# Sharing the straight-block pair sums between GpSimd and the Vector engine, with deferred reductions

A Trainium2 kernel in raw Bass, reviewed for correctness before it was run.

## The reference

~~~python
import numpy as np
import jax
import jax.numpy as jnp
def _softmax(x, axis=-1):
    return jax.nn.softmax(x, axis=axis)
def _gelu(x):
    return jax.nn.gelu(x, approximate=True)
def _silu(x):
    return jax.nn.silu(x)
def _sigmoid(x):
    return jax.nn.sigmoid(x)
def _layernorm(x, axis=-1, eps=1e-05):
    m = jnp.mean(x, axis=axis, keepdims=True)
    v = jnp.var(x, axis=axis, keepdims=True)
    return (x - m) / jnp.sqrt(v + eps)
def _scatter_add(tgt, idx, src, axis=0):
    return tgt.at[idx].add(src)
def _segment_sum(src, seg, n):
    return jax.ops.segment_sum(src, seg, n)
kernel_name = 'mk_dlrm_tower_d1_rec_r8_303dd6'
def setup_inputs(seed: int=0):
    np.random.seed(seed)
    _w = jnp.asarray
    def _rec_inputs():
        import jax
        import jax.numpy as jnp
        _tk = jax.random.key(seed)
        dense_ctx = jax.random.normal(jax.random.fold_in(_tk, 190), (1024, 16), jnp.float32)
        ids = jnp.stack([jax.random.randint(jax.random.fold_in(_tk, 200 + f), (1024,), 0, v, jnp.int32) for f, v in enumerate([12500, 125000, 1000, 12500, 12500, 125000, 12500, 125000, 1000, 1000, 1000, 1000, 1250, 1000, 1250, 12500, 1250, 1000, 12500, 1250, 12500, 12500, 1250, 1000, 1250, 1250, 1000, 1000, 1000, 1000, 1000, 1000])], axis=1)
        tbl_0 = 0.05 * jax.random.normal(jax.random.fold_in(_tk, 500 + 0), (12500, 64), jnp.float32)
        tbl_1 = 0.05 * jax.random.normal(jax.random.fold_in(_tk, 500 + 1), (125000, 64), jnp.float32)
        tbl_2 = 0.05 * jax.random.normal(jax.random.fold_in(_tk, 500 + 2), (1000, 64), jnp.float32)
        tbl_3 = 0.05 * jax.random.normal(jax.random.fold_in(_tk, 500 + 3), (12500, 64), jnp.float32)
        tbl_4 = 0.05 * jax.random.normal(jax.random.fold_in(_tk, 500 + 4), (12500, 64), jnp.float32)
        tbl_5 = 0.05 * jax.random.normal(jax.random.fold_in(_tk, 500 + 5), (125000, 64), jnp.float32)
        tbl_6 = 0.05 * jax.random.normal(jax.random.fold_in(_tk, 500 + 6), (12500, 64), jnp.float32)
        tbl_7 = 0.05 * jax.random.normal(jax.random.fold_in(_tk, 500 + 7), (125000, 64), jnp.float32)
        tbl_8 = 0.05 * jax.random.normal(jax.random.fold_in(_tk, 500 + 8), (1000, 64), jnp.float32)
        tbl_9 = 0.05 * jax.random.normal(jax.random.fold_in(_tk, 500 + 9), (1000, 64), jnp.float32)
        tbl_10 = 0.05 * jax.random.normal(jax.random.fold_in(_tk, 500 + 10), (1000, 64), jnp.float32)
        tbl_11 = 0.05 * jax.random.normal(jax.random.fold_in(_tk, 500 + 11), (1000, 64), jnp.float32)
        tbl_12 = 0.05 * jax.random.normal(jax.random.fold_in(_tk, 500 + 12), (1250, 64), jnp.float32)
        tbl_13 = 0.05 * jax.random.normal(jax.random.fold_in(_tk, 500 + 13), (1000, 64), jnp.float32)
        tbl_14 = 0.05 * jax.random.normal(jax.random.fold_in(_tk, 500 + 14), (1250, 64), jnp.float32)
        tbl_15 = 0.05 * jax.random.normal(jax.random.fold_in(_tk, 500 + 15), (12500, 64), jnp.float32)
        tbl_16 = 0.05 * jax.random.normal(jax.random.fold_in(_tk, 500 + 16), (1250, 64), jnp.float32)
        tbl_17 = 0.05 * jax.random.normal(jax.random.fold_in(_tk, 500 + 17), (1000, 64), jnp.float32)
        tbl_18 = 0.05 * jax.random.normal(jax.random.fold_in(_tk, 500 + 18), (12500, 64), jnp.float32)
        tbl_19 = 0.05 * jax.random.normal(jax.random.fold_in(_tk, 500 + 19), (1250, 64), jnp.float32)
        tbl_20 = 0.05 * jax.random.normal(jax.random.fold_in(_tk, 500 + 20), (12500, 64), jnp.float32)
        tbl_21 = 0.05 * jax.random.normal(jax.random.fold_in(_tk, 500 + 21), (12500, 64), jnp.float32)
        tbl_22 = 0.05 * jax.random.normal(jax.random.fold_in(_tk, 500 + 22), (1250, 64), jnp.float32)
        tbl_23 = 0.05 * jax.random.normal(jax.random.fold_in(_tk, 500 + 23), (1000, 64), jnp.float32)
        tbl_24 = 0.05 * jax.random.normal(jax.random.fold_in(_tk, 500 + 24), (1250, 64), jnp.float32)
        tbl_25 = 0.05 * jax.random.normal(jax.random.fold_in(_tk, 500 + 25), (1250, 64), jnp.float32)
        tbl_26 = 0.05 * jax.random.normal(jax.random.fold_in(_tk, 500 + 26), (1000, 64), jnp.float32)
        tbl_27 = 0.05 * jax.random.normal(jax.random.fold_in(_tk, 500 + 27), (1000, 64), jnp.float32)
        tbl_28 = 0.05 * jax.random.normal(jax.random.fold_in(_tk, 500 + 28), (1000, 64), jnp.float32)
        tbl_29 = 0.05 * jax.random.normal(jax.random.fold_in(_tk, 500 + 29), (1000, 64), jnp.float32)
        tbl_30 = 0.05 * jax.random.normal(jax.random.fold_in(_tk, 500 + 30), (1000, 64), jnp.float32)
        tbl_31 = 0.05 * jax.random.normal(jax.random.fold_in(_tk, 500 + 31), (1000, 64), jnp.float32)
        _rk = jax.random.fold_in(_tk, 7)
        W_top1 = 0.0441942 * jax.random.normal(jax.random.fold_in(_tk, 801), (512, 512), jnp.float32)
        W_top2 = 0.0441942 * jax.random.normal(jax.random.fold_in(_tk, 802), (512, 256), jnp.float32)
        W_top3 = 0.0625 * jax.random.normal(jax.random.fold_in(_tk, 803), (256, 1), jnp.float32)
        b_top1 = jnp.zeros((512,), jnp.float32)
        b_top2 = jnp.zeros((256,), jnp.float32)
        return (dense_ctx, ids, tbl_0, tbl_1, tbl_2, tbl_3, tbl_4, tbl_5, tbl_6, tbl_7, tbl_8, tbl_9, tbl_10, tbl_11, tbl_12, tbl_13, tbl_14, tbl_15, tbl_16, tbl_17, tbl_18, tbl_19, tbl_20, tbl_21, tbl_22, tbl_23, tbl_24, tbl_25, tbl_26, tbl_27, tbl_28, tbl_29, tbl_30, tbl_31, W_top1, b_top1, W_top2, b_top2, W_top3)
    dense_ctx, ids, tbl_0, tbl_1, tbl_2, tbl_3, tbl_4, tbl_5, tbl_6, tbl_7, tbl_8, tbl_9, tbl_10, tbl_11, tbl_12, tbl_13, tbl_14, tbl_15, tbl_16, tbl_17, tbl_18, tbl_19, tbl_20, tbl_21, tbl_22, tbl_23, tbl_24, tbl_25, tbl_26, tbl_27, tbl_28, tbl_29, tbl_30, tbl_31, W_top1, b_top1, W_top2, b_top2, W_top3 = _rec_inputs()
    def _L0_rec_setup():
        import jax, jax.numpy as jnp
        import numpy as np
        B = 256
        NUM_FIELDS = 32
        EMBED = 64
        P = NUM_FIELDS * (NUM_FIELDS - 1) // 2
        _ROW, _COL = np.triu_indices(NUM_FIELDS, k=1)
        ROW_IDX = jnp.asarray(_ROW, dtype=jnp.int32)
        COL_IDX = jnp.asarray(_COL, dtype=jnp.int32)
        key = jax.random.key(seed)
        k1, k2 = jax.random.split(key)
        emb_inputs = jax.random.normal(k1, (B, NUM_FIELDS, EMBED), dtype=jnp.float32)
        fan_in = P * EMBED
        fan_out = EMBED
        std = float(np.sqrt(2.0 / (fan_in + fan_out)))
        kernel = jax.random.normal(k2, (EMBED, P, EMBED), dtype=jnp.float32) * std
        return {'emb_inputs': emb_inputs, 'kernel': kernel}
    _L0_rec_all = _L0_rec_setup()
    _L0_rec_in = {k: v for k, v in _L0_rec_all.items() if k in ('kernel',)}
    del _L0_rec_all
    return {'dense_ctx': dense_ctx, 'ids': ids, 'tbl_0': tbl_0, 'tbl_1': tbl_1, 'tbl_2': tbl_2, 'tbl_3': tbl_3, 'tbl_4': tbl_4, 'tbl_5': tbl_5, 'tbl_6': tbl_6, 'tbl_7': tbl_7, 'tbl_8': tbl_8, 'tbl_9': tbl_9, 'tbl_10': tbl_10, 'tbl_11': tbl_11, 'tbl_12': tbl_12, 'tbl_13': tbl_13, 'tbl_14': tbl_14, 'tbl_15': tbl_15, 'tbl_16': tbl_16, 'tbl_17': tbl_17, 'tbl_18': tbl_18, 'tbl_19': tbl_19, 'tbl_20': tbl_20, 'tbl_21': tbl_21, 'tbl_22': tbl_22, 'tbl_23': tbl_23, 'tbl_24': tbl_24, 'tbl_25': tbl_25, 'tbl_26': tbl_26, 'tbl_27': tbl_27, 'tbl_28': tbl_28, 'tbl_29': tbl_29, 'tbl_30': tbl_30, 'tbl_31': tbl_31, 'W_top1': W_top1, 'b_top1': b_top1, 'W_top2': W_top2, 'b_top2': b_top2, 'W_top3': W_top3, 'L0_rec_kernel': _L0_rec_in['kernel']}
def reference(dense_ctx, ids, tbl_0, tbl_1, tbl_2, tbl_3, tbl_4, tbl_5, tbl_6, tbl_7, tbl_8, tbl_9, tbl_10, tbl_11, tbl_12, tbl_13, tbl_14, tbl_15, tbl_16, tbl_17, tbl_18, tbl_19, tbl_20, tbl_21, tbl_22, tbl_23, tbl_24, tbl_25, tbl_26, tbl_27, tbl_28, tbl_29, tbl_30, tbl_31, W_top1, b_top1, W_top2, b_top2, W_top3, L0_rec_kernel):
    import jax
    import jax.numpy as jnp
    def _L0_rec_ref(emb_inputs, kernel):
        import jax, jax.numpy as jnp
        import numpy as np
        B = 256
        NUM_FIELDS = 32
        EMBED = 64
        P = NUM_FIELDS * (NUM_FIELDS - 1) // 2
        _ROW, _COL = np.triu_indices(NUM_FIELDS, k=1)
        ROW_IDX = jnp.asarray(_ROW, dtype=jnp.int32)
        COL_IDX = jnp.asarray(_COL, dtype=jnp.int32)
        p = emb_inputs[:, ROW_IDX]
        q = emb_inputs[:, COL_IDX]
        return jnp.einsum('bne,hne,bnh->bn', p, kernel, q)
    e = jnp.stack([tbl_0[ids[:, 0]], tbl_1[ids[:, 1]], tbl_2[ids[:, 2]], tbl_3[ids[:, 3]], tbl_4[ids[:, 4]], tbl_5[ids[:, 5]], tbl_6[ids[:, 6]], tbl_7[ids[:, 7]], tbl_8[ids[:, 8]], tbl_9[ids[:, 9]], tbl_10[ids[:, 10]], tbl_11[ids[:, 11]], tbl_12[ids[:, 12]], tbl_13[ids[:, 13]], tbl_14[ids[:, 14]], tbl_15[ids[:, 15]], tbl_16[ids[:, 16]], tbl_17[ids[:, 17]], tbl_18[ids[:, 18]], tbl_19[ids[:, 19]], tbl_20[ids[:, 20]], tbl_21[ids[:, 21]], tbl_22[ids[:, 22]], tbl_23[ids[:, 23]], tbl_24[ids[:, 24]], tbl_25[ids[:, 25]], tbl_26[ids[:, 26]], tbl_27[ids[:, 27]], tbl_28[ids[:, 28]], tbl_29[ids[:, 29]], tbl_30[ids[:, 30]], tbl_31[ids[:, 31]]], axis=1)
    z = _L0_rec_ref(e, L0_rec_kernel)
    z = z.reshape(z.shape[0], -1)
    h = jnp.concatenate([z, dense_ctx], axis=1)
    h = jnp.maximum(h @ W_top1 + b_top1, 0.0)
    h = jnp.maximum(h @ W_top2 + b_top2, 0.0)
    y = h @ W_top3
    return y
_drawn_inputs = setup_inputs
def setup_inputs(seed=0):
    import zlib
    import numpy as np
    out = dict(_drawn_inputs(seed))
    spreads = {'b_top1': (0.0, 0.1), 'b_top2': (0.0, 0.1)}
    factors = {'tbl_0': 8.0,
     'tbl_1': 8.0,
     'tbl_2': 8.0,
     'tbl_3': 8.0,
     'tbl_4': 8.0,
     'tbl_5': 8.0,
     'tbl_6': 8.0,
     'tbl_7': 8.0,
     'tbl_8': 8.0,
     'tbl_9': 8.0,
     'tbl_10': 8.0,
     'tbl_11': 8.0,
     'tbl_12': 8.0,
     'tbl_13': 8.0,
     'tbl_14': 8.0,
     'tbl_15': 8.0,
     'tbl_16': 8.0,
     'tbl_17': 8.0,
     'tbl_18': 8.0,
     'tbl_19': 8.0,
     'tbl_20': 8.0,
     'tbl_21': 8.0,
     'tbl_22': 8.0,
     'tbl_23': 8.0,
     'tbl_24': 8.0,
     'tbl_25': 8.0,
     'tbl_26': 8.0,
     'tbl_27': 8.0,
     'tbl_28': 8.0,
     'tbl_29': 8.0,
     'tbl_30': 8.0,
     'tbl_31': 8.0,
     'L0_rec_kernel': 8.0}
    for name, (base, spread) in spreads.items():
        noise = np.random.default_rng([zlib.crc32(name.encode()), seed]).standard_normal(out[name].shape)
        drawn = base * np.exp(spread * noise) if base else spread * noise
        out[name] = jnp.asarray(drawn.astype(out[name].dtype))
    for name, factor in factors.items():
        out[name] = (out[name] * factor).astype(out[name].dtype)
    return out
~~~

## The kernel before

This version passed the check below.

~~~python
from contextlib import ExitStack
from dataclasses import dataclass
import numpy as np
import concourse.bass as bass
from concourse import mybir
F32 = mybir.dt.float32
I32 = mybir.dt.int32
ALU = mybir.AluOpType
ACT = mybir.ActivationFunctionType
AX_X = mybir.AxisListType.X
P = 128
FIELDS = 32
EMBED = 64
BATCH = 1024
DENSE = 16
HID1, HID2 = 512, 256
TILES = BATCH // P
PAIRS = FIELDS * (FIELDS - 1) // 2
HALVES = 2
SLOTS = 8
BANK = SLOTS * EMBED
GROUPS = 4
GROUP = FIELDS // GROUPS
GROUP_PAIRS = GROUP // 2
@dataclass(frozen=True)
class Work:
    lower: tuple
    upper: tuple
    products: tuple
    slots: int = SLOTS
    def pieces(self):
        both = [(0, *p) for p in self.lower], [(1, *p) for p in self.upper]
        return [p for k in range(2) for side in both for p in side[k:k + 1]]
def full(m, c):
    return Work(((m, 0, SLOTS),), ((m, 0, SLOTS),), ((0, SLOTS, SLOTS * c, SLOTS * c),))
def own_first(g):
    m, f = GROUP_PAIRS * g, GROUP * g
    return Work(((m + 1, 0, 3), (m + 2, 3, 4)), ((m + 1, 0, 2), (m + 2, 2, 5)),
                ((0, 2, f, f), (2, 1, f + 3, f + 4), (3, 4, f, f)), 7)
def own_last(g):
    m, f = GROUP_PAIRS * g, GROUP * g
    return Work(((m, 0, 1), (m + 3, 1, 6)), ((m + 3, 0, 7),), ((0, 1, f + 1, f + 6), (1, 6, f, f)), 7)
def plan_blocks():
    def fulls(m):
        return [full(m, c) for c in range(m // GROUP_PAIRS)]
    blocks = [
        own_first(0), own_last(0), *fulls(4), *fulls(5), *fulls(6), own_first(1), *fulls(7), own_last(1),
        *fulls(8), *fulls(9), *fulls(10), own_first(2), *fulls(11), own_last(2),
        *fulls(12), *fulls(13), *fulls(14), own_first(3), *fulls(15)[:2], own_last(3), *fulls(15)[2:]]
    order = "SSTTTSSSTSTTTSST" "TSTTSTSSSTTSSTST"
    plan = list(zip(blocks, [kind == "T" for kind in order], strict=True))
    assert all(len(b.products) == 1 for b, turned in plan if turned)
    return plan
PLAN = plan_blocks()
BLOCKS = [b for b, _ in PLAN]
TURNED = [t for _, t in PLAN]
NB = len(BLOCKS)
NT = sum(TURNED)
NS = NB - NT
K_AT = [EMBED * sum(b.slots for b in BLOCKS[:n]) for n in range(NB + 1)]
T_INDEX = [sum(TURNED[:n]) for n in range(NB)]
S_INDEX = [n - T_INDEX[n] for n in range(NB)]
STRAIGHT_AT = [n for n in range(NB) if not TURNED[n]]
TURNED_AT = [n for n in range(NB) if TURNED[n]]
FIRST_PARTS = [(0, 4), (4, 6), (6, 8), (8, 10), (10, 12), (12, 14), (14, 16)]
SECOND_PARTS = [(0, 4), (4, 8), (8, 12), (12, 16)]
PARTS = [(0, 8), (8, 12), (12, 16)]
def parts_of(t):
    return (FIRST_PARTS, SECOND_PARTS)[t] if t < 2 else PARTS
def part_of(parts, n):
    return next(p for p, (_, stop) in enumerate(parts) if max(piece[0] for piece in BLOCKS[n].lower) < stop)
LOW = SLOTS // 2
ON_DVE = 4
USLOTS = 3
SRING = 8
H0S = 3
YS = 2
TRING = 13
EMBS = 2
GATHER_AT = [
    ("u", 9), ("u", 10), ("u", 12), ("mlp", 2), ("u", 13), ("u", 14), ("u", 15), ("u", 17), ("u", 18), ("mlp", 4),
    ("u", 19), ("u", 21), ("u", 22), ("pick", 0), ("pick", 3), ("u", 24), ("u", 26), ("pick", 4), ("pick", 7),
    ("u", 28), ("u", 29), ("u", 31), ("pick", 10)]
OWN_GATHER_AT = [
    ("u", 0), ("u", 1), ("u", 3), ("pick", 15), ("u", 4), ("u", 5), ("u", 6), ("u", 8), ("mlp", 0)]
FIRST_GATHERS = {10: ("turn", 0), 12: ("u", 0), 14: ("u", 1), 16: ("turn", 1), 18: ("u", 2), 20: ("u", 3),
                 21: ("turn", 2), 22: ("u", 4), 23: ("u", 5), 24: ("u", 6), 25: ("turn", 3), 26: ("u", 7),
                 27: ("u", 8), 28: ("u", 9), 29: ("turn", 4), 30: ("u", 10), 31: ("u", 11)}
SECOND_GATHERS = [
    ("u", 12), ("u", 13), ("u", 14), ("u", 15), ("turn", 5), ("u", 16), ("u", 17), ("u", 18), ("u", 19), ("u", 20),
    ("turn", 6), ("u", 21), ("u", 22), ("u", 24), ("u", 25), ("pick", 1), ("u", 26), ("u", 27), ("pick", 5),
    ("u", 28), ("u", 29), ("u", 30), ("u", 31)]
assert len(GATHER_AT) + len(OWN_GATHER_AT) == FIELDS and len(SECOND_GATHERS) == len(GATHER_AT)
def gather_step(t, f):
    early = f < len(GATHER_AT)
    tile, step = (t - 1, GATHER_AT[f]) if early else (t, OWN_GATHER_AT[f - len(GATHER_AT)])
    return tile, step
def places(n):
    b = BLOCKS[n]
    found = []
    for half, side in enumerate((b.lower, b.upper)):
        with_k = {at + d: 2 * m + half for m, at, w in side for d in range(w)}
        other = {p[0] + d: p[2 + half] + d for p in b.products for d in range(p[1])}
        found += [(half * SLOTS + s, with_k[s], other[s]) for s in range(b.slots)]
    return found
def act_slots(n):
    return [s for s, _, _ in places(n)][:HALVES * BLOCKS[n].slots - ON_DVE]
ACT_COLUMN = [sum(len(act_slots(k)) for k in range(n) if not TURNED[k]) for n in range(NB)]
ON_ACT = sum(len(act_slots(n)) for n in range(NB) if not TURNED[n])
STRAIGHT = ON_ACT + NS * ON_DVE
S_CHUNKS = (STRAIGHT + DENSE) // P
T_CHUNKS = NT * HALVES * SLOTS // P
DIRECT_FROM = 3
PHASES_AT = {7: 0, 9: 1, 10: 2, 12: 3, 17: 4, 19: 5}
RELU_AT = {0: (10, 0), 1: (17, 0)}
PHASES = len(PHASES_AT)
DIRECT_TO = RELU_AT[1][0] + (RELU_AT[1][1] > 0)
FIRST_DIRECT = ACT_COLUMN[DIRECT_FROM]
STOP_DIRECT = ACT_COLUMN[DIRECT_TO]
LAST_STRAIGHT = max(n for n in range(NB) if not TURNED[n])
LAST_ON_ACT = BLOCKS[LAST_STRAIGHT].slots
LAST_SHARED = ACT_COLUMN[LAST_STRAIGHT] + LAST_ON_ACT
CHUNKS = S_CHUNKS + T_CHUNKS
QUAD = 32
PICK = T_CHUNKS * P
assert (STRAIGHT + DENSE) % P == 0 and (NT * HALVES * SLOTS) % P == 0 and CHUNKS == 4
def sum_place(b, half, d):
    return d % T_CHUNKS, QUAD * (half * HALVES + d // T_CHUNKS), b
def pair_row(i, j):
    i, j = min(i, j), max(i, j)
    return i * (2 * FIELDS - i - 1) // 2 + j - i - 1
def w1_rows():
    rows = [None] * (T_CHUNKS * P)
    for n in range(NB):
        if TURNED[n]:
            for s, j, i in places(n):
                chunk, quad, place = sum_place(T_INDEX[n], s // SLOTS, s % SLOTS // 2)
                rows[chunk * P + quad + 2 * place + s % 2] = pair_row(i, j)
    straight = [n for n in range(NB) if not TURNED[n]]
    rows += [pair_row(i, j) for n in straight for s, i, j in places(n) if s in act_slots(n)]
    rows += [pair_row(i, j) for n in straight for s, i, j in places(n) if s not in act_slots(n)]
    return rows + list(range(PAIRS, PAIRS + DENSE))
K_PER_LOAD = 2
K_WITH_PART = [4, 6, 8, 10, 12, 14, 16]
FIRST_TURN_AT = {0: 0, 2: 1, 4: 2, 7: 3, 10: 4, 16: 5, 21: 6}
EARLY_TURN_AT = 27
FIRST_EARLY_TURN_AT = 28
SECOND_TURN_AT = {0: 1, 5: 2, 12: 3}
TURN_AT = {4: 1, 12: 2}
def own_turns(t):
    return SECOND_TURN_AT if t == 1 else TURN_AT
def early_turn(t, n):
    return t + 1 < TILES and n == (EARLY_TURN_AT if t else FIRST_EARLY_TURN_AT)
def slot_uses():
    uses = []
    for t in range(TILES):
        for n in range(NB):
            if t == 0 and n in FIRST_TURN_AT:
                uses.append(("turn", 0, FIRST_TURN_AT[n]))
            uses.append(("u", t, n))
            if t > 0 and n in own_turns(t):
                uses.append(("turn", t, own_turns(t)[n]))
            if early_turn(t, n):
                uses.append(("turn", t + 1, 0))
    return uses
SLOT_USE = {use: at for at, use in enumerate(slot_uses())}
def used(t, n):
    return SLOT_USE["u", t, n] + 1
def turned(t, n):
    return SLOT_USE["turn", t, part_of(parts_of(t), n)] + 1
assert all(turned(t, n) < used(t, n) for t in range(TILES) for n in range(NB))
PORTION = NT // 4
LATE_SPREAD_AT, SUMS_AT, LATE_SUMS_AT, SPREAD_AT = 4, 23, 27, 31
SPREAD_COPY_AT, LOGIT_COPY_AT = (4, 9), (21, 6)
LAST_SPREAD_AT = 29
PICKS_AT = [SUMS_AT, LATE_SUMS_AT, SPREAD_AT, LATE_SPREAD_AT]
STEPS = 3
LOGIT = CHUNKS - 1
def build(nc, ids, tables, k_pairs, dense, w1, b1, w2, b2, w3, ident, pick, out):
    with ExitStack() as ctx:
        def sb(name, shape, dt=F32):
            return ctx.enter_context(nc.sbuf_tensor(name, shape, dt))
        def sem(name):
            return ctx.enter_context(nc.semaphore(name))
        k_sb = sb("k_sb", [P, K_AT[NB]])
        emb = [sb(f"emb{u}", [P, FIELDS * EMBED]) for u in range(EMBS)]
        emb_t = [sb(f"emb_t{u}", [P, FIELDS // 2, P]) for u in range(2)]
        prod_s = sb("prod_s", [P, SRING * HALVES * BANK])
        prod_t = [sb(f"prod_t{s}", [P, HALVES * BANK]) for s in range(TRING)]
        h0 = [sb(f"h0_{t}", [P, STRAIGHT + DENSE]) for t in range(H0S)]
        h0_t = sb("h0_t", [P, CHUNKS, P])
        h1_t = sb("h1_t", [P, 4, P])
        h2_t = sb("h2_t", [P, 2, P])
        y_row = sb("y_row", [1, YS * P])
        w1_sb = sb("w1_sb", [P, 4, HID1])
        w2_sb = sb("w2_sb", [P, 4, HID2])
        w3_sb = sb("w3_sb", [P, 2])
        b1_sb = sb("b1_sb", [P, 4])
        b2_sb = sb("b2_sb", [P, 2])
        id_sb = sb("id_sb", [P, P])
        pick_sb = sb("pick_sb", [P, 62])
        ids_sb = sb("ids_sb", [P, TILES, FIELDS], I32)
        u_ps = [ctx.enter_context(nc.psum_tensor(f"u_ps{s}", [P, HALVES * BANK], F32)) for s in range(USLOTS)]
        side_ps = ctx.enter_context(nc.psum_tensor("side_ps", [P, 4, P], F32))
        acc_ps = ctx.enter_context(nc.psum_tensor("acc_ps", [P, 4, P], F32))
        mlp_ps = [side_ps[:, :2], acc_ps[:, 2:]]
        first_ids_loaded = sem("first_ids_loaded")
        ids_loaded = sem("ids_loaded")
        id_loaded = sem("id_loaded")
        pick_loaded = sem("pick_loaded")
        weights_loaded = sem("weights_loaded")
        dense_loaded = [sem(f"dense_loaded{b}") for b in range(H0S)]
        first_gathered = [sem(f"first_gathered{p}") for p in range(len(FIRST_PARTS))]
        second_gathered = [sem(f"second_gathered{p}") for p in range(len(SECOND_PARTS))]
        gathered = [[sem(f"gathered{b}_{p}") for p in range(len(PARTS))] for b in range(EMBS)]
        k_loaded = [sem(f"k_loaded{c}") for c in range(K_WITH_PART[-1])]
        slot_filled = sem("slot_filled")
        slot_emptied = sem("slot_emptied")
        summed_v = sem("summed_v")
        summed_a = sem("summed_a")
        acc_copied = sem("acc_copied")
        picked = sem("picked")
        side_spread = sem("side_spread")
        mlp_part = sem("mlp_part")
        acc_emptied = sem("acc_emptied")
        logit_mm = sem("logit_mm")
        side_copied = sem("side_copied")
        last_turned = sem("last_turned")
        last_copied = sem("last_copied")
        last_h1_mm = sem("last_h1_mm")
        last_h1_a = sem("last_h1_a")
        last_h1_v = sem("last_h1_v")
        last_h2_mm = sem("last_h2_mm")
        last_h2_a = sem("last_h2_a")
        last_h2_v = sem("last_h2_v")
        y_copied = sem("y_copied")
        stored = [sem(f"stored{b}") for b in range(YS)]
        last = TILES - 1
        h1_ps = [u_ps[SLOT_USE["u", last, n] % USLOTS][:, half * BANK:half * BANK + P]
                 for n in (NB - 3, NB - 2) for half in range(2)]
        h2_ps = [u_ps[SLOT_USE["u", last, NB - 1] % USLOTS][:, half * BANK:half * BANK + P] for half in range(2)]
        spread_ps = acc_ps[:, 4 - S_CHUNKS:]
        acc = acc_ps[:].rearrange("p c b -> p (c b)")
        def buffer(t, n):
            at = (t * NS + S_INDEX[n]) % SRING
            return prod_s[:, at * HALVES * BANK:(at + 1) * HALVES * BANK]
        block = ctx.enter_context(nc.Block())
        @block.gpsimd
        def _(pool):
            pool.wait_ge(first_ids_loaded, 16)
            for t in range(TILES):
                if t == 1:
                    pool.wait_ge(ids_loaded, 16)
                for f in range(FIELDS):
                    part = next(p for p, (_, stop) in enumerate(parts_of(t)) if f < 2 * stop)
                    arrived = (first_gathered, second_gathered)[t][part] if t < 2 else gathered[t % EMBS][part]
                    if t == 0 and f in FIRST_GATHERS or t == 1 and f < len(SECOND_GATHERS):
                        kind, at = SECOND_GATHERS[f] if t else FIRST_GATHERS[f]
                        if kind == "pick":
                            pool.wait_ge(picked, at + 1)
                        else:
                            pool.wait_ge(slot_emptied, SLOT_USE[kind, 0, at] + 1)
                    elif t > 0:
                        tile, (kind, at) = gather_step(t, f)
                        if kind == "u":
                            pool.wait_ge(slot_filled, used(tile, at))
                        elif kind == "pick":
                            of = tile - 1 if at >= 3 * PORTION else tile
                            pool.wait_ge(picked, of * NT + at + 1)
                        else:
                            pool.wait_ge(mlp_part, (tile - 1) * PHASES + at + 1)
                    nc.gpsimd.indirect_dma_start(
                        emb[t % EMBS][:, f * EMBED:(f + 1) * EMBED], None, tables[f],
                        bass.IndirectOffsetOnAxis(ap=ids_sb[:, t, f:f + 1], axis=0),
                    ).then_inc(arrived, 16)
        @block.sync
        def _(sp):
            by_tile = ids.rearrange("(t p) f -> p t f", p=P)
            sp.dma_start(ids_sb[:, 0], by_tile[:, 0]).then_inc(first_ids_loaded, 16)
            sp.dma_start(id_sb[:], ident).then_inc(id_loaded, 16)
            sp.dma_start(ids_sb[:, 1:], by_tile[:, 1:]).then_inc(ids_loaded, 16)
            c = 0
            for p, stop in enumerate(K_WITH_PART):
                while c < stop:
                    if c == 1 or (c > 1 and c == K_WITH_PART[p - 1]):
                        first, last = FIRST_PARTS[p]
                        sp.wait_ge(first_gathered[p], 16 * 2 * (last - first))
                    cols = slice(K_AT[c * K_PER_LOAD], K_AT[min((c + 1) * K_PER_LOAD, NB)])
                    sp.dma_start(k_sb[:, cols], k_pairs[:, cols]).then_inc(k_loaded[c], 16)
                    c += 1
            sp.dma_start(pick_sb[:], pick).then_inc(pick_loaded, 16)
            def load_dense(t):
                sp.dma_start(h0[t % H0S][:, STRAIGHT:], dense[bass.ts(t, P), :]).then_inc(dense_loaded[t % H0S], 16)
            for t in range(H0S):
                load_dense(t)
            sp.dma_start(w1_sb[:], w1.rearrange("(c p) n -> p c n", p=P)).then_inc(weights_loaded, 16)
            sp.dma_start(w2_sb[:], w2.rearrange("(c p) n -> p c n", p=P)).then_inc(weights_loaded, 16)
            sp.dma_start(w3_sb[:], w3).then_inc(weights_loaded, 16)
            sp.dma_start(b1_sb[:], b1).then_inc(weights_loaded, 16)
            sp.dma_start(b2_sb[:], b2).then_inc(weights_loaded, 16)
            for t in range(TILES):
                sp.wait_ge(y_copied, t + 1)
                sp.dma_start(out[:, bass.ts(t, P)], y_row[:, bass.ts(t % YS, P)]).then_inc(stored[t % YS], 16)
                if t + H0S < TILES:
                    load_dense(t + H0S)
            for b in range(YS):
                sp.wait_ge(stored[b], 16 * (TILES // YS))
        @block.scalar
        def _(act):
            def sum_block(t, n, first, stop):
                act.wait_ge(slot_emptied, used(t, n))
                product = buffer(t, n)
                here = act_slots(n)[:LAST_ON_ACT] if (t, n) == (last, LAST_STRAIGHT) else act_slots(n)
                for at in range(first, min(stop, len(here))):
                    slot = product[:, here[at] * EMBED:(here[at] + 1) * EMBED]
                    column = ACT_COLUMN[n] + at
                    to = h0[t % H0S] if DIRECT_FROM <= n < DIRECT_TO else acc
                    done = nc.scalar.activation(slot, slot, ACT.Copy, accum_out=to[:, column:column + 1])
                    if at == len(here) - 1:
                        done.then_inc(summed_a, 1)
            def empty_acc(t):
                act.wait_ge(summed_a, t * NS + S_INDEX[DIRECT_FROM])
                nc.scalar.activation(h0[t % H0S][:, :FIRST_DIRECT], acc[:, :FIRST_DIRECT], ACT.Copy).then_inc(acc_emptied, 1)
            def copy_acc(t):
                act.wait_ge(summed_a, (t + 1) * NS)
                stop = ON_ACT if t < last else LAST_SHARED
                nc.scalar.activation(h0[t % H0S][:, STOP_DIRECT:stop], acc[:, STOP_DIRECT:stop], ACT.Copy).then_inc(acc_copied, 1)
            def copy_spread(t):
                act.wait_ge(side_spread, t + 1)
                nc.scalar.activation(h0_t[:], side_ps[:], ACT.Copy).then_inc(side_copied, 1)
            def hidden1(t):
                act.wait_ge(mlp_part, PHASES * t + 4)
                for m in range(4):
                    done = nc.scalar.activation(h1_t[:, m], mlp_ps[m // 2][:, m % 2], ACT.Relu, bias=b1_sb[:, m:m + 1])
                done.then_inc(side_copied, 1)
            def hidden2(t):
                act.wait_ge(mlp_part, PHASES * t + 6)
                for m in range(2):
                    done = nc.scalar.activation(h2_t[:, m], mlp_ps[m][:, 0], ACT.Relu, bias=b2_sb[:, m:m + 1])
                done.then_inc(side_copied, 1)
            def copy_logit(t):
                act.wait_ge(logit_mm, t + 1)
                if t + 1 < TILES:
                    act.wait_ge(picked, (t + 1) * NT + PORTION)
                if t >= YS:
                    act.wait_ge(stored[t % YS], 16 * (t // YS))
                nc.scalar.activation(y_row[:, bass.ts(t % YS, P)], side_ps[0:1, LOGIT], ACT.Copy).then_inc(y_copied, 1)
            for t in range(TILES):
                if t == 1:
                    act.wait_ge(weights_loaded, 80)
                for n in range(NB):
                    if n == DIRECT_FROM:
                        empty_acc(t)
                    begun = 0
                    for step, (at, sums) in ((copy_logit, LOGIT_COPY_AT), (copy_spread, SPREAD_COPY_AT),
                                             (hidden1, RELU_AT[0]), (hidden2, RELU_AT[1])):
                        if t > 0 and at == n:
                            if not TURNED[n] and sums > begun:
                                sum_block(t, n, begun, sums)
                                begun = sums
                            step(t - 1)
                    if not TURNED[n]:
                        sum_block(t, n, begun, HALVES * SLOTS)
                    if t > 0 and n == 0:
                        copy_acc(t - 1)
            copy_acc(last)
            act.wait_ge(picked, TILES * NT)
            nc.scalar.activation(h0_t[:, :T_CHUNKS], side_ps[:, :T_CHUNKS], ACT.Copy).then_inc(last_copied, 1)
            act.wait_ge(last_turned, 1)
            nc.scalar.activation(h0_t[:, T_CHUNKS:], spread_ps, ACT.Copy).then_inc(last_copied, 1)
            for m in (0, 2):
                act.wait_ge(last_h1_mm, m + 1)
                nc.scalar.activation(h1_t[:, m], h1_ps[m], ACT.Relu, bias=b1_sb[:, m:m + 1]).then_inc(last_h1_a, 1)
            act.wait_ge(last_h2_mm, 1)
            nc.scalar.activation(h2_t[:, 0], h2_ps[0], ACT.Relu, bias=b2_sb[:, 0:1]).then_inc(last_h2_a, 1)
            copy_logit(last)
        @block.vector
        def _(dve):
            def copy_turned(t, part):
                at = SLOT_USE["turn", t, part]
                dve.wait_ge(slot_filled, at + 1)
                first, last = parts_of(t)[part]
                turned_half = u_ps[at % USLOTS][:].rearrange("p (h m b) -> p m h b", h=HALVES, b=P // 2)
                nc.vector.tensor_copy(emb_t[t % 2][:, first:last, :].rearrange("p m (h b) -> p m h b", h=HALVES),
                                      turned_half[:, :last - first]).then_inc(slot_emptied, 1)
            def multiply(t, n):
                at = SLOT_USE["u", t, n]
                dve.wait_ge(slot_filled, at + 1)
                u = u_ps[at % USLOTS][:].rearrange("p (h x) -> p h x", h=HALVES)
                if TURNED[n]:
                    at = t * NT + T_INDEX[n]
                    (_, _, i0, _), = BLOCKS[n].products
                    low = emb_t[t % 2][:, i0 // 2:i0 // 2 + LOW, :].rearrange("p k b -> p (k b)")
                    done = nc.vector.tensor_tensor(
                        prod_t[at % TRING][:].rearrange("p (h x) -> p h x", h=HALVES), u,
                        low.unsqueeze(1).to_broadcast([P, HALVES, BANK]), ALU.mult)
                else:
                    at = t * NS + S_INDEX[n]
                    if at >= SRING:
                        dve.wait_ge(summed_a, at - SRING + 1)
                    product = buffer(t, n).rearrange("p (h x) -> p h x", h=HALVES)
                    by_field = emb[t % EMBS][:].rearrange("p (f e) -> p f e", e=EMBED)
                    for s, w, lower, upper in BLOCKS[n].products:
                        cols = slice(s * EMBED, (s + w) * EMBED)
                        if lower == upper:
                            low = emb[t % EMBS][:, lower * EMBED:(lower + w) * EMBED]
                            low = low.unsqueeze(1).to_broadcast([P, HALVES, w * EMBED])
                        else:
                            low = by_field[:, lower:upper + 1:upper - lower]
                        done = nc.vector.tensor_tensor(product[:, :, cols], u[:, :, cols], low, ALU.mult)
                done.then_inc(slot_emptied, 1)
            def sum_two(t, k):
                first, second = STRAIGHT_AT[k], STRAIGHT_AT[k + 1]
                dve.wait_ge(slot_emptied, used(t, second))
                if (t, second) == (last, LAST_STRAIGHT):
                    upper = buffer(t, second)[:, BANK:BANK + (ON_ACT - LAST_SHARED) * EMBED]
                    nc.vector.tensor_reduce(h0[t % H0S][:, LAST_SHARED:ON_ACT],
                                            upper.rearrange("p (n e) -> p n e", e=EMBED), AX_X, ALU.add)
                step = HALVES * BANK + (BLOCKS[second].slots - BLOCKS[first].slots) * EMBED
                start = (t * NS + k) % SRING * HALVES * BANK + (SLOTS + BLOCKS[first].slots - ON_DVE) * EMBED
                column = ON_ACT + k * ON_DVE
                nc.vector.tensor_reduce(h0[t % H0S][:, column:column + 2 * ON_DVE].rearrange("p (k n) -> p k n", k=2),
                                        two_runs(start, step), AX_X, ALU.add).then_inc(summed_v, 1)
            def two_runs(start, step):
                both = prod_s[:, start:start + 2 * step] if start + 2 * step <= SRING * HALVES * BANK else None
                if both is None:
                    both = prod_s[:, start + ON_DVE * EMBED - step:start + ON_DVE * EMBED + step]
                    return both.rearrange("p (k x) -> p k x", k=2)[:, :, step - ON_DVE * EMBED:].rearrange(
                        "p k (n e) -> p k n e", e=EMBED)
                return both.rearrange("p (k x) -> p k x", k=2)[:, :, :ON_DVE * EMBED].rearrange(
                    "p k (n e) -> p k n e", e=EMBED)
            for t in range(TILES):
                for n in range(NB):
                    if t == 0 and n in FIRST_TURN_AT:
                        copy_turned(0, FIRST_TURN_AT[n])
                    multiply(t, n)
                    if t > 0 and n in own_turns(t):
                        copy_turned(t, own_turns(t)[n])
                    if early_turn(t, n):
                        copy_turned(t + 1, 0)
                    if n > 0 and not TURNED[n - 1] and S_INDEX[n - 1] % 2 == 1:
                        sum_two(t, S_INDEX[n - 1] - 1)
                if not TURNED[NB - 1]:
                    sum_two(t, NS - 2)
            dve.wait_ge(weights_loaded, 80)
            for m in (1, 3):
                dve.wait_ge(last_h1_mm, m + 1)
                nc.vector.tensor_scalar(h1_t[:, m], h1_ps[m], b1_sb[:, m:m + 1], 0.0, ALU.add, ALU.max,
                                        ).then_inc(last_h1_v, 1)
            dve.wait_ge(last_h2_mm, 2)
            nc.vector.tensor_scalar(h2_t[:, 1], h2_ps[1], b2_sb[:, 1:2], 0.0, ALU.add, ALU.max).then_inc(last_h2_v, 1)
        @block.tensor
        def _(pe):
            def slot_free(at):
                if at >= USLOTS:
                    pe.wait_ge(slot_emptied, at - USLOTS + 1)
                return u_ps[at % USLOTS]
            def turn_part(t, part):
                first, stop = parts_of(t)[part]
                if t < 2:
                    pe.wait_ge((first_gathered, second_gathered)[t][part], 16 * 2 * (stop - first))
                else:
                    pe.wait_ge(gathered[t % EMBS][part], 16 * 2 * (stop - first) * (t // EMBS))
                u = slot_free(SLOT_USE["turn", t, part])
                for m in range(first, stop):
                    for half in range(HALVES):
                        rows = slice(half * P // 2, (half + 1) * P // 2)
                        at = half * BANK + (m - first) * P // 2
                        done = nc.tensor.transpose(u[:, at:at + P // 2],
                                                   emb[t % EMBS][rows, 2 * m * EMBED:(2 * m + 2) * EMBED],
                                                   id_sb[rows, rows])
                done.then_inc(slot_filled, 1)
            def block_u(t, n):
                at = SLOT_USE["u", t, n]
                if turned(t, n) > at - USLOTS + 1:
                    pe.wait_ge(slot_emptied, turned(t, n))
                u = slot_free(at)
                if t == 0:
                    pe.wait_ge(k_loaded[n // K_PER_LOAD], 16)
                if TURNED[n]:
                    (m, _, _), = BLOCKS[n].lower
                    for d in range(LOW):
                        for half in range(HALVES):
                            rows = slice(half * EMBED, (half + 1) * EMBED)
                            done = nc.tensor.matmul(
                                u[:, half * BANK + d * P:half * BANK + (d + 1) * P],
                                k_sb[rows, K_AT[n] + d * P:K_AT[n] + (d + 1) * P],
                                emb_t[t % 2][rows, m], start=True, stop=True)
                else:
                    for half, m, s, w in BLOCKS[n].pieces():
                        rows = slice(half * EMBED, (half + 1) * EMBED)
                        done = nc.tensor.matmul(
                            u[:, half * BANK + s * EMBED:half * BANK + (s + w) * EMBED], emb_t[t % 2][rows, m],
                            k_sb[rows, K_AT[n] + s * EMBED:K_AT[n] + (s + w) * EMBED], start=True, stop=True)
                done.then_inc(slot_filled, 1)
            def pick_sums(t, first, stop):
                for b in range(first, stop):
                    at = t * NT + b
                    pe.wait_ge(slot_emptied, used(t, TURNED_AT[b]))
                    for half in range(HALVES):
                        for d in range(0, LOW, T_CHUNKS):
                            _, quad, place = sum_place(b, half, d)
                            cols = slice(half * BANK + d * P, half * BANK + d * P + PICK)
                            done = nc.tensor.matmul(
                                side_ps[quad:quad + QUAD, :T_CHUNKS].rearrange("p c b -> p (c b)"),
                                pick_sb[:, 30 - 2 * place:62 - 2 * place], prod_t[at % TRING][:, cols],
                                start=(b == 0), stop=(b == NT - 1))
                    done.then_inc(picked, 1)
            def sums(t):
                if t > 0:
                    logit(t - 1)
                pick_sums(t, 0, PORTION)
            def late_sums(t):
                if t > 0:
                    pe.wait_ge(y_copied, t)
                pick_sums(t, PORTION, 2 * PORTION)
            def late_spread(t):
                pick_sums(t, 3 * PORTION, NT)
                spread_straight(t, side_ps[:, T_CHUNKS:]).then_inc(side_spread, 1)
            def spread_straight(t, to):
                pe.wait_ge(dense_loaded[t % H0S], 16 * (t // H0S + 1))
                pe.wait_ge(summed_v, (t + 1) * NS // 2)
                pe.wait_ge(acc_copied, t + 1)
                for c in range(S_CHUNKS):
                    done = nc.tensor.transpose(to[:, c], h0[t % H0S][:, c * P:(c + 1) * P], id_sb[:])
                return done
            def layer(to, weights, x, swapped, m0, m1):
                for c in range(4):
                    for half, m in enumerate((m1, m0) if swapped else (m0, m1)):
                        rows = slice(half * P // 2, (half + 1) * P // 2)
                        done = nc.tensor.matmul(to[m], weights[rows, c, m * P:(m + 1) * P], x[rows, c],
                                                start=(not swapped and c == 0), stop=(swapped and c == 3))
                done.then_inc(mlp_part, 1)
            def hidden(t, phase):
                if phase == 0:
                    pe.wait_ge(side_copied, STEPS * t + 1)
                    pe.wait_ge(acc_emptied, t + 2)
                elif phase == 4:
                    pe.wait_ge(side_copied, STEPS * t + 2)
                else:
                    pe.wait_ge(mlp_part, PHASES * t + phase)
                pair, swapped = phase // 2, phase % 2 == 1
                if pair < 2:
                    layer([mlp_ps[m // 2][:, m % 2] for m in range(4)], w1_sb, h0_t, swapped, pair, pair + 2)
                else:
                    layer([mlp_ps[m][:, 0] for m in range(2)], w2_sb, h1_t, swapped, 0, 1)
            def logit(t):
                pe.wait_ge(side_copied, STEPS * t + 3)
                logit_sums().then_inc(logit_mm, 1)
            def logit_sums():
                for c in range(2):
                    done = nc.tensor.matmul(side_ps[0:1, LOGIT], w3_sb[:, c:c + 1], h2_t[:, c],
                                            start=(c == 0), stop=(c == 1))
                return done
            def last_hidden1(m, first, stop):
                for c in range(first, stop):
                    done = nc.tensor.matmul(h1_ps[m], w1_sb[:, c, m * P:(m + 1) * P], h0_t[:, c],
                                            start=(c == 0), stop=(c == CHUNKS - 1))
                return done
            def last_hidden2():
                pe.wait_ge(slot_emptied, used(last, NB - 1))
                for c in range(4):
                    if c % 2 == 0:
                        pe.wait_ge(last_h1_a, c // 2 + 1)
                    else:
                        pe.wait_ge(last_h1_v, c // 2 + 1)
                    for m in range(2):
                        done = nc.tensor.matmul(h2_ps[m], w2_sb[:, c, m * P:(m + 1) * P], h1_t[:, c],
                                                start=(c == 0), stop=(c == 3))
                        if c == 3:
                            done.then_inc(last_h2_mm, 1)
            pe.wait_ge(id_loaded, 16)
            for t in range(TILES):
                if t == 1:
                    pe.wait_ge(weights_loaded, 80)
                for n in range(NB):
                    if t == 0 and n in FIRST_TURN_AT:
                        turn_part(0, FIRST_TURN_AT[n])
                    block_u(t, n)
                    if t > 0:
                        if n == LATE_SPREAD_AT:
                            late_spread(t - 1)
                        if n in own_turns(t):
                            turn_part(t, own_turns(t)[n])
                        if n in PHASES_AT:
                            hidden(t - 1, PHASES_AT[n])
                    if n == SUMS_AT:
                        if t == 0:
                            pe.wait_ge(pick_loaded, 16)
                        sums(t)
                    if n == LATE_SUMS_AT:
                        late_sums(t)
                    if early_turn(t, n):
                        turn_part(t + 1, 0)
                    if n == (SPREAD_AT if t + 1 < TILES else LAST_SPREAD_AT):
                        pick_sums(t, 2 * PORTION, 3 * PORTION)
            pick_sums(last, 3 * PORTION, NT - 1)
            pick_sums(last, NT - 1, NT)
            spread_straight(last, spread_ps).then_inc(last_turned, 1)
            pe.wait_ge(slot_emptied, used(last, NB - 2))
            pe.wait_ge(last_copied, 1)
            for m in range(4):
                last_hidden1(m, 0, T_CHUNKS)
            pe.wait_ge(last_copied, 2)
            for m in range(4):
                last_hidden1(m, T_CHUNKS, CHUNKS).then_inc(last_h1_mm, 1)
            last_hidden2()
            pe.wait_ge(last_h2_a, 1)
            pe.wait_ge(last_h2_v, 1)
            logit_sums().then_inc(logit_mm, 1)
def by_partition(v):
    return np.ascontiguousarray(np.asarray(v).reshape(-1, P).T)
def k_by_block(k):
    blocks = np.empty((HALVES * EMBED, K_AT[NB]), k.dtype)
    for n in range(NB):
        for s, with_k, other in places(n):
            pair = k[:, pair_row(with_k, other)]
            half, at = s // SLOTS, K_AT[n] + s % SLOTS * EMBED
            blocks[half * EMBED:(half + 1) * EMBED, at:at + EMBED] = pair if with_k > other else pair.T
    return blocks
def kernel(**inputs):
    import concourse.bacc as bacc
    from concourse.bass_utils import run_bass_kernel_spmd
    pick = np.zeros((P, 62), np.float32)
    pick[:EMBED, 30] = 1
    pick[EMBED:, 31] = 1
    arrays = {
        "ids": np.asarray(inputs["ids"]),
        "k_pairs": np.ascontiguousarray(k_by_block(np.asarray(inputs["L0_rec_kernel"]))),
        "dense": np.asarray(inputs["dense_ctx"]),
        "w1": np.asarray(inputs["W_top1"])[w1_rows()],
        "b1": by_partition(inputs["b_top1"]),
        "w2": np.asarray(inputs["W_top2"]),
        "b2": by_partition(inputs["b_top2"]),
        "w3": by_partition(inputs["W_top3"]),
        "ident": np.eye(P, dtype=np.float32),
        "pick": pick,
    }
    for f in range(FIELDS):
        arrays[f"tbl_{f}"] = np.asarray(inputs[f"tbl_{f}"])
    nc = bacc.Bacc("TRN2", target_bir_lowering=False, num_devices=1)
    ap = {n: nc.dram_tensor(n, a.shape, mybir.dt.from_np(a.dtype), kind="ExternalInput").ap()
          for n, a in arrays.items()}
    out = nc.dram_tensor("out", (1, BATCH), F32, kind="ExternalOutput").ap()
    build(nc, ap["ids"], [ap[f"tbl_{f}"] for f in range(FIELDS)], ap["k_pairs"], ap["dense"],
          ap["w1"], ap["b1"], ap["w2"], ap["b2"], ap["w3"], ap["ident"], ap["pick"], out)
    r = run_bass_kernel_spmd(nc, [arrays], core_ids=[0])
    return r.results[0]["out"].reshape(BATCH, 1)
~~~

## The change

The Vector engine reduces 64-wide products for four slots of every straight block, two blocks at a time. For four of the eight block pairs in every tile after the first, GpSimd now adds the upper 32 columns of each product onto the lower 32 in place. The Vector engine then reduces only 32 columns. The adds are placed behind chosen gathers in the GpSimd stream, the matching reductions are moved later in the block loop, and a new semaphore `halves_added` hands the data over.

~~~diff
--- before.py
+++ after.py
@@ -90,8 +90,19 @@
     ("u", 12), ("u", 13), ("u", 14), ("u", 15), ("turn", 5), ("u", 16), ("u", 17), ("u", 18), ("u", 19), ("u", 20),
     ("turn", 6), ("u", 21), ("u", 22), ("u", 24), ("u", 25), ("pick", 1), ("u", 26), ("u", 27), ("pick", 5),
     ("u", 28), ("u", 29), ("u", 30), ("u", 31)]
 assert len(GATHER_AT) + len(OWN_GATHER_AT) == FIELDS and len(SECOND_GATHERS) == len(GATHER_AT)
+HALVED_BEHIND = {10: 2, 18: 6, 24: 8, 28: 10}
+HALVED_SUM_AT = {2: 14, 6: 22, 8: 28, 10: 31}
+HALVED = sorted(HALVED_SUM_AT)
+def halved(t, k):
+    return t > 0 and k in HALVED
+def halved_before(t, k):
+    return max(t - 1, 0) * len(HALVED) + sum(j < k for j in HALVED if t > 0)
+def gather_behind(n):
+    early = [f for f, (kind, at) in enumerate(GATHER_AT) if kind == "u" and at == n]
+    own = [f + len(GATHER_AT) for f, (kind, at) in enumerate(OWN_GATHER_AT) if kind == "u" and at == n]
+    return 1 if early else 0, (early + own)[0]
 def gather_step(t, f):
     early = f < len(GATHER_AT)
     tile, step = (t - 1, GATHER_AT[f]) if early else (t, OWN_GATHER_AT[f - len(GATHER_AT)])
     return tile, step
@@ -216,8 +227,9 @@
         k_loaded = [sem(f"k_loaded{c}") for c in range(K_WITH_PART[-1])]
         slot_filled = sem("slot_filled")
         slot_emptied = sem("slot_emptied")
         summed_v = sem("summed_v")
+        halves_added = sem("halves_added")
         summed_a = sem("summed_a")
         acc_copied = sem("acc_copied")
         picked = sem("picked")
         side_spread = sem("side_spread")
@@ -243,11 +255,29 @@
         acc = acc_ps[:].rearrange("p c b -> p (c b)")
         def buffer(t, n):
             at = (t * NS + S_INDEX[n]) % SRING
             return prod_s[:, at * HALVES * BANK:(at + 1) * HALVES * BANK]
+        def two_runs(start, step):
+            both = prod_s[:, start:start + 2 * step] if start + 2 * step <= SRING * HALVES * BANK else None
+            if both is None:
+                both = prod_s[:, start + ON_DVE * EMBED - step:start + ON_DVE * EMBED + step]
+                return both.rearrange("p (k x) -> p k x", k=2)[:, :, step - ON_DVE * EMBED:].rearrange(
+                    "p k (n e) -> p k n e", e=EMBED)
+            return both.rearrange("p (k x) -> p k x", k=2)[:, :, :ON_DVE * EMBED].rearrange(
+                "p k (n e) -> p k n e", e=EMBED)
+        def pair_products(t, k):
+            first, second = STRAIGHT_AT[k], STRAIGHT_AT[k + 1]
+            step = HALVES * BANK + (BLOCKS[second].slots - BLOCKS[first].slots) * EMBED
+            start = (t * NS + k) % SRING * HALVES * BANK + (SLOTS + BLOCKS[first].slots - ON_DVE) * EMBED
+            return two_runs(start, step)
         block = ctx.enter_context(nc.Block())
         @block.gpsimd
         def _(pool):
+            def add_halves(t, k):
+                pool.wait_ge(slot_emptied, used(t, STRAIGHT_AT[k + 1]))
+                products = pair_products(t, k)
+                low, high = products[:, :, :, :EMBED // 2], products[:, :, :, EMBED // 2:]
+                nc.gpsimd.tensor_tensor(low, low, high, ALU.add).then_inc(halves_added, 1)
             pool.wait_ge(first_ids_loaded, 16)
             for t in range(TILES):
                 if t == 1:
                     pool.wait_ge(ids_loaded, 16)
@@ -272,8 +302,15 @@
                     nc.gpsimd.indirect_dma_start(
                         emb[t % EMBS][:, f * EMBED:(f + 1) * EMBED], None, tables[f],
                         bass.IndirectOffsetOnAxis(ap=ids_sb[:, t, f:f + 1], axis=0),
                     ).then_inc(arrived, 16)
+                    for n, k in HALVED_BEHIND.items():
+                        ahead, gather = gather_behind(n)
+                        if f == gather and t - ahead > 0:
+                            add_halves(t - ahead, k)
+            for n, k in HALVED_BEHIND.items():
+                if gather_behind(n)[0]:
+                    add_halves(last, k)
         @block.sync
         def _(sp):
             by_tile = ids.rearrange("(t p) f -> p t f", p=P)
             sp.dma_start(ids_sb[:, 0], by_tile[:, 0]).then_inc(first_ids_loaded, 16)
@@ -415,21 +452,15 @@
                 if (t, second) == (last, LAST_STRAIGHT):
                     upper = buffer(t, second)[:, BANK:BANK + (ON_ACT - LAST_SHARED) * EMBED]
                     nc.vector.tensor_reduce(h0[t % H0S][:, LAST_SHARED:ON_ACT],
                                             upper.rearrange("p (n e) -> p n e", e=EMBED), AX_X, ALU.add)
-                step = HALVES * BANK + (BLOCKS[second].slots - BLOCKS[first].slots) * EMBED
-                start = (t * NS + k) % SRING * HALVES * BANK + (SLOTS + BLOCKS[first].slots - ON_DVE) * EMBED
+                products = pair_products(t, k)
+                if halved(t, k):
+                    dve.wait_ge(halves_added, halved_before(t, k) + 1)
+                    products = products[:, :, :, :EMBED // 2]
                 column = ON_ACT + k * ON_DVE
                 nc.vector.tensor_reduce(h0[t % H0S][:, column:column + 2 * ON_DVE].rearrange("p (k n) -> p k n", k=2),
-                                        two_runs(start, step), AX_X, ALU.add).then_inc(summed_v, 1)
-            def two_runs(start, step):
-                both = prod_s[:, start:start + 2 * step] if start + 2 * step <= SRING * HALVES * BANK else None
-                if both is None:
-                    both = prod_s[:, start + ON_DVE * EMBED - step:start + ON_DVE * EMBED + step]
-                    return both.rearrange("p (k x) -> p k x", k=2)[:, :, step - ON_DVE * EMBED:].rearrange(
-                        "p k (n e) -> p k n e", e=EMBED)
-                return both.rearrange("p (k x) -> p k x", k=2)[:, :, :ON_DVE * EMBED].rearrange(
-                    "p k (n e) -> p k n e", e=EMBED)
+                                        products, AX_X, ALU.add).then_inc(summed_v, 1)
             for t in range(TILES):
                 for n in range(NB):
                     if t == 0 and n in FIRST_TURN_AT:
                         copy_turned(0, FIRST_TURN_AT[n])
@@ -437,10 +468,13 @@
                     if t > 0 and n in own_turns(t):
                         copy_turned(t, own_turns(t)[n])
                     if early_turn(t, n):
                         copy_turned(t + 1, 0)
-                    if n > 0 and not TURNED[n - 1] and S_INDEX[n - 1] % 2 == 1:
+                    if n > 0 and not TURNED[n - 1] and S_INDEX[n - 1] % 2 == 1 and not halved(t, S_INDEX[n - 1] - 1):
                         sum_two(t, S_INDEX[n - 1] - 1)
+                    for k in HALVED:
+                        if halved(t, k) and n == HALVED_SUM_AT[k]:
+                            sum_two(t, k)
                 if not TURNED[NB - 1]:
                     sum_two(t, NS - 2)
             dve.wait_ge(weights_loaded, 80)
             for m in (1, 3):
~~~

## The check

The check is the build for the chip, then a run in the instruction-level simulator with its race detector on. The run must end, and the outputs must be finite and agree with the reference within bounds. The ways it can end:

A. it passes
B. a data race: two accesses to the same memory (SBUF, PSUM or DRAM) that nothing orders, a PSUM bank conflict among them
C. a semaphore race: a wait that different increments can meet, or an increment or clear that is not ordered with a wait and can change what the wait sees
D. deadlock or hang: instructions wait on each other for ever, whether the build finds the cycle, the simulator stops, or the run times out
E. NaN or inf turns up in an output or on the way
F. wrong values: finite, but they differ from the reference by more than the check allows
G. a read of memory that was never written or still holds another tile's data, or an access out of bounds
H. the build refuses the kernel: no space, an operand or instruction that the hardware rules do not allow, or a check of the builder such as low-precision accumulation
I. the chip stops the program with an error

## The review, before the run

**Schedule.** `STRAIGHT_AT` is 0, 1, 5, 6, 7, 9, 13, 14, 17, 20, 22, 23, 24, 27, 28, 30. The halved pairs are therefore k=2 (blocks 5, 6), k=6 (13, 14), k=8 (17, 20) and k=10 (22, 23). Their reductions now run after `multiply` of n=14, 22, 28 and 31. `gather_behind` gives gathers 1, 8, 15 and 19, all with `ahead` = 1.

**Products into GpSimd.** DVE writes `prod_s`. `pool.wait_ge(slot_emptied, used(t, STRAIGHT_AT[k + 1]))` covers the second block and, since only DVE increments `slot_emptied` and does so in order, the first block too.

**GpSimd into DVE.** The reduction waits `halves_added >= halved_before(t, k) + 1`. GpSimd adds in the order 2, 6, 8, 10 per tile. Tiles 1 to 6 are added inside the loop (t=2..7) and tile 7 in the tail loop, 28 increments in all. The largest wait is 6·4+3+1 = 28. The semaphore has one producer, in order.

**ACT against GpSimd.** ACT writes its own slots in place. These are 0–11 of a full block, and 0–6 with 8–10 of a seven-slot block. GpSimd touches 12–15 or 11–14, so they are disjoint.

**Ring reuse.** `prod_s` has eight buffers and NS=16.
- k=2 uses buffers 2, 3, which blocks 22, 23 rewrite; its reduction is at 14.
- k=6 uses 6, 7, rewritten by 28, 30; its reduction is at 22.
- k=8 uses 0, 1, rewritten by the next tile's blocks 0, 1; its reduction is at 28.
- k=10 uses 2, 3, rewritten by the next tile's 5, 6; its reduction is at 31.

DVE has already waited for the add in each case, so its later overwrite is ordered behind both of GpSimd's reads and its write.

**Access patterns.** k=6 is the wrapping case: start 6912, step 960, and 6912+1920 exceeds 8192. The alternate path takes columns 6208:8128 and yields 6912:7168 and 7872:8128, the right slots 12–15 and 11–14. k=2 gives 2752 and 3840, also right. The add's output equals its first input, and the upper half is disjoint. The operand has three free dimensions. The Trainium skill's page on DVE scalar operands and state describes `tensor_tensor` as three 3-D patterns, and its SBUF page keeps partitions out of those dimensions, so it fits. All operands are in SBUF, which GpSimd can reach.

**Deadlock, the least trusted place.** DVE now waits on GpSimd, GpSimd waits on PE through the gathers, and PE waits on DVE.
- A DVE wait at n follows `multiply(t, n)`, so PE has finished everything before `block_u(t, n)`.
- k=2 at 14 needs gathers up to `("u", 10)`, plus the previous `("mlp", 0)` issued at PE n=7.
- k=6 at 22 needs `("u", 18)` and mlp 2 at PE n=10.
- k=8 at 28 needs `("u", 24)`, mlp 4 at PE n=17 and picks 0, 3 at n=23.
- k=10 at 31 needs `("u", 28)` and pick 7 at n=27.

All of these precede the wait.

PE's early turn at 27 needs gathers 0–15 of the next tile. The adds ahead of gather 15 are k=2 and k=6, which need only blocks 6 and 14. Each add's own `slot_emptied` wait (6, 14, 20, 23) lies beyond only those reductions whose adds were issued earlier. In the last tile the adds follow gather 31, which is released at PE n=7, before the n=12 turn needs it. No cycle remains.

**Sum counts.** `summed_v` still gets eight increments per tile, all before the next tile. `wait_ge(summed_v, (t + 1) * NS // 2)` in `spread_straight` therefore still means the whole tile. On the last tile the extra `upper` reduction precedes increments 63 and 64 on the same engine.

**Other.** Tile 0 keeps the old path, since `halved` needs t>0. Gathers keep their waits and only move later. `last` in the GpSimd body is the outer `TILES - 1`. There is no new memory and only one more semaphore. Numerics change only the fp32 summation order.

Chances: A 91%, B 2%, C 1%, D 2%, E 0.5%, F 1%, G 0.5%, H 1.5%, I 0.5%.

Forecast: A

## The result

The version passed the check. It also gave the right result on a Trainium2 chip.

## Which parts matter

Each of these was run through the same check:

- the change without its part at lines 419 to 443 (from `step = HALVES * BANK + (BLOCKS[second].slots - BLOCKS[first].slots) * `) of the kernel before: failed with a data race ("RaceCondition: Single-core race (core 0) / WRITE(prod_s) without proper synchronization with prior op READ(prod_s) which is DVE instruction #78, but this WRITE is only synchronized with DVE instructions through #77. / Prior Instruction I-3008 : DVE TensorReduce wait:S[slot_emptied]>=49 out=[dt.float32@h0_1_set+184:[[256, 128], [1, 8]]] in=[dt.float32@prod_s_set+2752:[[8192, 128], [1088, 2], [64, 4], [1, 64]]] op=AluOpType.add axis=AxisListType.X  update:S[summed_v]++1")

## Why

**The handover between GpSimd and the Vector engine.** `add_halves` writes into `prod_s` in place, and `sum_two` reads the same bytes. In the version that passed, `dve.wait_ge(halves_added, halved_before(t, k) + 1)` places the reduction after the add. The run without the part from line 419 to 443 decides that something in that part is needed. It restores the old `sum_two`, which has no such wait and reduces 64 columns, and the old place in the block loop. GpSimd still adds.

The report fits pair k=2 of tile 1. Column 184 is 176 + 4·2, and `ON_ACT` is 176. The wait of 49 is `used(1, 6)`, because tile 0 takes 40 slot uses and block 6 is use 48. Counted from 1, tile 0 holds 60 DVE instructions in that version. The last product of block 7 is then #77 and the old reduction is #78.

GpSimd's add follows gather 1, whose `("u", 10)` wait reaches DVE only through `multiply(1, 7)`. PE may fill use 52 once 50 uses are emptied. That is exactly "only synchronized with DVE instructions through #77", so the add and the old reduction are unordered.

**Width.** The narrowed `products[:, :, :, :EMBED // 2]` belongs with the add. A 64-column reduction after the add would count the upper half twice. That slip alone was not run.

**Counting.** GpSimd adds in the order 2, 6, 8, 10 within each tile, behind gathers 1, 8, 15 and 19, with tile 7's adds in the tail loop. `HALVED` is sorted the same way, so `halved_before` is 0 for tile 1's k=2 and 27 for tile 7's k=10. There are 28 increments against a largest wait of 28. A target one too low would let a reduction pass on the previous add (not run).

**Deferral.** The old place would be too early for k=10. Each line below comes from the code.
- DVE would stop after `multiply(t, 24)`, waiting for the add.
- The add stands behind gather 19, which waits for `("u", 28)`.
- The early turn at 27 takes a slot, so with three slots PE can fill block 28 only after DVE has emptied block 26.
- DVE empties block 26 later in its own code than the wait, so tiles 1 to 6 would lock up.

With `HALVED_SUM_AT` the reduction stands at 31 instead. The old place with the new wait was not run.

**Ring reuse.** The reduction must also come before DVE rewrites the buffers. Pair 2 is reduced at 14 and rewritten at 22; pair 6 at 22 and 28; pair 8 at 28 and next tile's 0; pair 10 at 31 and next tile's 5. Since DVE has waited for the add, its overwrite is ordered behind GpSimd's reads and write. Deferring past the rewrite would lose the products (not run).

**ACT.** Within each straight block its in-place slots and the four slots for DVE are disjoint, so there `Copy` and the add touch different bytes. Across ring reuse they can share a slot: slot 11 of buffer 2 belongs to the add for block 5 and to `Copy` for block 22. That `Copy` waits for DVE's rewrite of the buffer, and the next rewrite waits on `summed_a`, so the two are ordered.

**Not settled.** The run with the part left out took away the wait, the narrowing and the deferral together. It does not show which of them would fail alone or how. It reports only the first conflict.

## On a chip

The result states that the version also gave the right result on a Trainium2 chip, so correctness there rests on that run. The Trainium skill's GPSIMD reference says that the eight cores are not ordered between consecutive Pool instructions; by the code, every add works within its own partitions and is handed over by its completion increment, so this does not bite. The same page says that GpSimd shares its SBUF interfaces with the Vector engine, so whether the split saves time is not shown.

## The review in hindsight

The forecast was right. The step that decided it was the pair "GpSimd into DVE" and "Ring reuse": the reduction waits on a counted semaphore with one producer, and because of that wait the later overwrites are ordered too. The run with the part left out confirms that without the new reduction code the same bytes are unordered, on the very pair, k=2, that the review lists first.

The deadlock walk was also sound: for each reduction it named the gathers the add stands behind and the PE block that releases them. It showed that the chosen places are late enough. It did not say that k=10 could not have stayed at its old place, which is what makes the deferral more than a matter of speed; that is an omission, not an error.

## What to carry to other kernels

When an in-place step moves to another engine, find every reader and every other writer of those bytes and name the wait that orders each against the new step. The run with the part left out shows that an old reader kept beside a new writer can be a race even when both wait for the same producer. When the consumer of the new step also feeds the engines that release it, count slots to see how far they can run while the consumer waits. Check the lower limit set by that count together with the upper limit set by buffer reuse.
